# A change to a kernel

A Trainium2 kernel in Tile for eight cores. Each change is traced through the code before it is run; then its result is given, and at the end why.

## The inputs

From the reference program:

~~~python
kernel_name = 'mk_vit_tower_d1_tok_img512_r4_fbbe28'
~~~

The reference program's inputs, by name, type and shape, before any split over the cores:

~~~text
x: bfloat16 [8, 1, 128, 128]
L0_tok_W1_w: bfloat16 [128, 256]
L0_tok_W1_b: bfloat16 [128]
L0_tok_W1_sw: bfloat16 [128, 256]
L0_tok_W1_sb: bfloat16 [128]
L0_tok_W2_w: bfloat16 [128, 256]
L0_tok_W2_b: bfloat16 [128]
L0_tok_W2_sw: bfloat16 [128, 256]
L0_tok_W2_sb: bfloat16 [128]
L0_tok_W3_w: bfloat16 [128, 128]
L0_tok_W3_b: bfloat16 [128]
L0_tok_eps_in1: bfloat16 [256]
L0_tok_eps_out1: bfloat16 [128]
L0_tok_eps_in2: bfloat16 [256]
L0_tok_eps_out2: bfloat16 [128]
L0_attn_Wqkv: bfloat16 [384, 128]
L0_attn_bqkv: bfloat16 [384]
L0_attn_Wproj: bfloat16 [128, 128]
L0_attn_bproj: bfloat16 [128]
L0_ffn_ln_g: bfloat16 [128]
L0_ffn_ln_b: bfloat16 [128]
L0_ffn_wg_group: bfloat16 [128, 4]
L0_ffn_wg_inner: bfloat16 [4, 128, 8]
L0_ffn_W1: bfloat16 [4, 8, 128, 512]
L0_ffn_b1: bfloat16 [4, 8, 512]
L0_ffn_W2: bfloat16 [4, 8, 512, 128]
L0_ffn_b2: bfloat16 [4, 8, 128]
L0_ffn_gln_g: bfloat16 [4, 128]
L0_ffn_gln_b: bfloat16 [4, 128]
~~~

## The kernel

This version passes the check below. Lines that stand in the diff are not repeated here, as marked.

~~~python
import math
import ml_dtypes
import numpy as np
from concourse import bass, mybir
BF = mybir.dt.bfloat16
F32 = mybir.dt.float32
A = mybir.ActivationFunctionType
OP = mybir.AluOpType
AX = mybir.AxisListType
EPS = 1e-5
EPS2 = EPS * EPS / (1 + EPS)
def input_shard_spec():
    g = ("core_a", "core_b")
    return {
        "x": (("core_a", "core_b", "hbm"), None, None, None),
        "L0_ffn_W1": (g, "hbm", None, None),
        "L0_ffn_W2": (g, "hbm", None, None),
        "L0_ffn_b1": (g, "hbm", None),
        "L0_ffn_b2": (g, "hbm", None),
    }
def _hilo(a):
    hi = a.astype(ml_dtypes.bfloat16)
    lo = (a - hi.astype(np.float64)).astype(ml_dtypes.bfloat16)
    return hi, lo
def _consts():
    bf = ml_dtypes.bfloat16
    perm = np.zeros((128, 128))
    for i in range(64):
        perm[2 * i, 2 * i + 1] = -1.0
        perm[2 * i + 1, 2 * i] = 1.0
    pos = np.arange(64, dtype=np.float64)[:, None]
    div = np.exp(np.arange(0, 128, 2, dtype=np.float64) * (-math.log(10000.0) / 128))
    pe = np.stack([np.sin(pos * div), np.cos(pos * div)], -1).reshape(64, 128)
    h1, l1 = _hilo((pe - pe.mean(1, keepdims=True)).T)
    h2, l2 = _hilo(pe)
    c1 = np.concatenate([perm.T.astype(bf), h1, l1, np.concatenate([h2, l2], 0)], 1).astype(bf)
    fr = 1.0 / 10000.0 ** (np.arange(0, 16, 2, dtype=np.float64) / 16)
    th = np.outer(np.arange(64, dtype=np.float64), fr)
    idx = (np.arange(128) % 16) // 2
    m0 = np.arange(128) % 32 < 16
    cf = np.zeros((128, 132), np.float32)
    cf[:, 0:64] = np.cos(th)[:, idx].T
    cf[:, 64:128] = np.sin(th)[:, idx].T
    cf[:, 128] = 0.25 * m0
    cf[:, 129] = 0.25 * ~m0
    cf[:, 130] = np.where(m0, math.log(0.25), -200.0)
    cf[:, 131] = np.where(m0, -200.0, math.log(0.25))
    return c1, cf, np.eye(40, 32).astype(bf)
def kernel(tc, ins, outs):
    nc = tc.nc
    T, V, S, G, SP = nc.tensor, nc.vector, nc.scalar, nc.gpsimd, nc.sync
    out = outs[0]
    c1_d, cf_d, sel_d = [nc.inline_tensor(a, name=n) for a, n in zip(_consts(), ("c1", "cf", "sel"))]
    i_ = lambda n: ins["L0_" + n]
    col = lambda d: d.rearrange("(c p) -> p c", p=128)
    with (
        tc.manual_schedule(),
        tc.sbuf_pool(name="sb", bufs=1) as pool,
        tc.psum_pool(name="ps", bufs=1) as pp,
    ):
        def sb(shape, dt, name):
            return pool.tile(shape, dt, name=name)
        def mm(o, l, r, start=True, stop=True, **k):
            return T.matmul(o, l, r, start=start, stop=stop, **k)
        bc = lambda ap, n: ap.to_broadcast([128, n])
        zall = sb([128, 8, 64], BF, "zall")
# ... lines 67 to 81 stand in the diff
        cf = sb([128, 132], F32, "cf")
        w1 = sb([128, 256], BF, "w1")
        w2 = sb([128, 256], BF, "w2")
        sw1 = sb([128, 256], BF, "sw1")
        sw2 = sb([128, 256], BF, "sw2")
        eps = sb([128, 6], BF, "eps")
        bb = sb([128, 2], BF, "bb")
        sbb = sb([128, 2], BF, "sbb")
        w3 = sb([128, 128], BF, "w3")
        wqkv = sb([128, 3, 128], BF, "wqkv")
        wproj = sb([128, 128], BF, "wproj")
        bcols = sb([128, 5], BF, "bcols")
        wgi = sb([128, 4, 8], BF, "wgi")
        wgg = sb([128, 4], BF, "wgg")
        lng = sb([128, 2], BF, "lng")
        glng = sb([128, 4], BF, "glng")
        glnb = sb([40, 128], BF, "glnb")
        fw1 = sb([128, 4, 512], BF, "fw1")
        fw2 = sb([128, 4, 4, 128], BF, "fw2")
        fb1 = sb([128, 4, 4], BF, "fb1")
# ... lines 102 to 123 stand in the diff
        ld(lng[:, 1:2], col(i_("ffn_ln_b")))
        ld(wgi[:], i_("ffn_wg_inner").rearrange("g d e -> d g e"))
        ld(wgg[:], i_("ffn_wg_group")[:, :])
        ld(fw1[:], i_("ffn_W1").rearrange("a b d h -> d (a b) h"))
        ld(fb1[:], i_("ffn_b1").rearrange("a b (p c) -> p (a b) c", c=4))
        ld(fw2[:], i_("ffn_W2").rearrange("a b (p c) d -> p (a b) c d", c=4))
        ld(fb2[:], i_("ffn_b2").rearrange("a b d -> d (a b)"))
        ld(glng[:], i_("ffn_gln_g").rearrange("g d -> d g"))
        V.memset(glnb[:], 0.0)
# ... lines 133 to 147 stand in the diff
        V.memset(epsc[:, 2:3], 2.0**-60)
        epsr = sb([1, 2], F32, "epsr")
        V.memset(epsr[:, 0:1], EPS2)
# ... lines 151 to 156 stand in the diff
        V.memset(browb[:], 0.0)
        V.memset(browb[:, 36:40], -1e30)
        gwall = sb([128, 40], F32, "gwall")
        V.memset(gwall[:], 0.0)
        vblk = sb([128, 640], BF, "vblk")
        oblk = sb([128, 640], BF, "oblk")
        V.memset(vblk[:], 0.0)
        V.memset(oblk[:], 0.0)
        def blk(tl, s2):
            v = tl[s2 * 64 : s2 * 64 + 64, :].rearrange("p (a x) -> p a x", x=320)[:, :, s2 * 32 : s2 * 32 + 288]
            return v.rearrange("p a (t y) -> p a t y", y=144)[:, :, :, 0:16]
        for s2 in range(2):
            V.memset(blk(oblk, s2), 1.0)
        V.tensor_scalar(out=cen, in0=eye, scalar1=-1.0 / 128, scalar2=None, op0=OP.add)
        eye2 = sb([128, 64], BF, "eye2")
        V.tensor_tensor(out=eye2[:], in0=eye[:, 0:64], in1=eye[:, 64:128], op=OP.add)
        eyef = sb([128, 128], F32, "eyef")
# ... lines 174 to 279 stand in the diff
        V.tensor_tensor(out=km[:], in0=rot[:, 1, :], in1=rsm[:, 2, :], op=OP.mult)
# ... lines 281 to 333 stand in the diff
        rz = sb([128, 64], F32, "rz")
# ... lines 335 to 380 stand in the diff
            sems=7,
        ) as cc:
            inc = cc.remote_dma_broadcast_einops(zall[:], zT[:], remote_sem=cc.sems[0], repeat="R p f -> S p R f")
            cc.wait_inc(cc.sems[0], inc, acquire=[zall[:]])
            lg = sb([64, 5, 8], F32, "lg")
            lgf = lg[:].rearrange("p a b -> p (a b)")
            V.scalar_tensor_tensor(
                out=lgf[:, 0:32], in0=plr[:, 0:32], scalar=rn[:, 0:1], in1=browb[:, 0:32], op0=OP.mult, op1=OP.add
            )
# ... lines 390 to 396 stand in the diff
                    mm(pb1[:, e, c : c + 1], w1v[:, e, c, :], lng[:, 1:2])
            dm(6)
            m8 = sb([64, 5, 8], F32, "m8")
            for i in range(5):
                V.max(out=m8[:, i, :], in_=lg[:, i, :])
            dl = sb([64, 45], F32, "dl")
            V.tensor_tensor(
                out=dl[:, 0:40].rearrange("p (a b) -> p a b", a=5), in0=lg[:], in1=m8[:, :, 0:1].to_broadcast([64, 5, 8]),
                op=OP.subtract,
            )
            V.tensor_tensor(out=dl[:, 40:45], in0=m8[:, :, 1], in1=m8[:, :, 0], op=OP.subtract)
            ex = sb([64, 45], F32, "ex")
            S.activation(ex[:], dl[:], A.Exp)
            mk = sb([64, 5, 8], F32, "mk")
            V.tensor_tensor(out=mk[:], in0=lg[:], in1=m8[:, :, 1:2].to_broadcast([64, 5, 8]), op=OP.is_ge)
            fb1f = sb([128, 4, 4], F32, "fb1f")
            V.tensor_tensor(out=fb1f[:], in0=pb1, in1=fb1[:], op=OP.add)
            fb2f = sb([128, 4], F32, "fb2f")
            V.tensor_copy(fb2f[:], fb2[:])
            glngf = sb([128, 4], F32, "glngf")
            V.tensor_copy(glngf[:], glng[:])
            sm = sb([64, 5], F32, "sm")
            V.tensor_scalar(out=sm[:], in0=ex[:, 40:45], scalar1=1.0, scalar2=None, op0=OP.add)
            V.tensor_tensor(out=mk[:], in0=ex[:, 0:40].rearrange("p (a b) -> p a b", a=5), in1=mk[:], op=OP.mult)
            V.reciprocal(out=sm[:], in_=sm[:])
            wt = sb([64, 5, 8], BF, "wt")
            V.tensor_tensor(out=wt[:], in0=mk[:], in1=sm[:].unsqueeze(2).to_broadcast([64, 5, 8]), op=OP.mult)
            zf = zall[:].rearrange("p a b -> p (a b)")
# ... lines 425 to 438 stand in the diff
                else:
                    V.tensor_scalar(
# ... lines 441 to 456 stand in the diff
                    recs[e][:], se[:], remote_sem=cc.sems[2 + e], rearrange="R p S f -> S p R f"
                )
                cc.wait_inc(cc.sems[2 + e], inc, acquire=[recs[e][:]])
# ... lines 460 to 466 stand in the diff
            inc = cc.remote_dma_broadcast_einops(wall[:], wtT[:], remote_sem=cc.sems[1], repeat="R p f -> S p R f")
            cc.wait_inc(cc.sems[1], inc, acquire=[wall[:]])
            up(0, 3, False)
            up(1, 0, True)
            up(1, 1, False)
            up(1, 2, True)
            up(1, 3, False)
            down(0)
            up(2, 0, True)
            gates(0)
            up(2, 1, False)
            up(2, 2, True)
            send(0)
            down(1)
            up(2, 3, False)
            gates(1)
            up(3, 0, True)
            send(1)
            down(2)
            up(3, 1, False)
            gates(2)
            up(3, 2, True)
            send(2)
# ... lines 490 to 503 stand in the diff
                for h in range(2):
                    mm(py, cen, recs[e][:, h::2, :], start=False, stop=e == 3 and h == 1)
            sq3 = sb([128, 4, 64], BF, "sq3")
# ... lines 507 to 513 stand in the diff
            S.activation(r3[:], pv3, A.Ln, bias=epsc[:, 0:1])
            S.activation(r3[:], r3[:], A.Exp, scale=-0.5)
            tg = sb([128, 4, 64], BF, "tg")
            V.tensor_tensor(out=tg[:], in0=yg[:], in1=r3[:], op=OP.mult)
            for g in range(4):
                mm(res, tg[:, g, :], eye, start=False, stop=g == 3)
            fin = sb([64, 128], BF, "fin")
            V.scalar_tensor_tensor(out=fin[:], in0=fr[:], scalar=rn[:, 1:2], in1=res, op0=OP.mult, op1=OP.add)
# ... lines 522 to 524 stand in the diff
~~~

## The check

Each version is built for the chip and then run in the instruction-level simulator with its race detector on. The run must end, and the outputs must be finite and agree with the reference within bounds. A version can fail by a data race, a semaphore race, a deadlock, NaN or inf, wrong values, a read of memory that it has not written, or a refusal by the build. The simulator fills memory that was never written with NaN and refuses most reads of bytes that still belong to an earlier tile. Tile gives a tile its slot at its first write; tiles of one tag take their slots in the order in which the code first writes them, while other ready work may be reordered; a deadlock over slots is found when the kernel is built.

## Change 1, to the kernel above

~~~diff
--- before.py
+++ after.py
@@ -67,15 +67,11 @@
         wall = sb([40, 8, 64], BF, "wall")
         recs = [sb([128, 8, 64], BF, f"rec{e}") for e in range(4)]
         every = sb([64, 8, 128], BF, "every")
-        P0 = pp.tile([128, 512], F32, name="P0")
-        P1 = pp.tile([128, 512], F32, name="P1")
-        P2 = pp.tile([128, 512], F32, name="P2")
-        PS = pp.tile([128, 4, 512], F32, name="PS")
-        P7 = pp.tile([128, 512], F32, name="P7")
-        P3, P4, P5, P6 = (PS[:, k, :] for k in range(4))
-        P7 = P7[:]
-        hct = P0[:, 0:64]
-        res = P1[0:64, 0:128]
+        hct_ = pp.tile([128, 512], F32, name="hct")
+        res_ = pp.tile([128, 512], F32, name="res")
+        hct, res = hct_[:, 0:64], res_[0:64, 0:128]
+        def bank(pl, name, tag, bufs):
+            return pl.tile([128, 512], F32, name=name, tag=tag, bufs=bufs)
         xt = sb([8, 8, 256], BF, "xt")
         cc1 = sb([128, 640], BF, "cc1")
         cen, eye = cc1[:, 0:128], cc1[:, 128:256]
@@ -102,22 +98,30 @@
         fb2 = sb([128, 4], BF, "fb2")
         selt = sb([40, 4], BF, "selt")
         S.preload_act_table_set("natural_log_exp_and_others")
-        G.dma_start(out=eps[:, 4:5], in_=col(i_("tok_eps_out1")))
-        G.dma_start(out=eps[:, 5:6], in_=col(i_("tok_eps_out2")))
+        onesb = sb([128, 128], BF, "onesb")
+        V.memset(onesb[:], 1.0)
+        G.affine_select(
+            out=eye, in_=onesb[:], pattern=[[-1, 128]], compare_op=OP.is_equal, fill=0.0, base=0, channel_multiplier=1
+        )
+        G.dma_start(out=eps[:, 0:2], in_=col(i_("tok_eps_in1")))
+        G.dma_start(out=eps[:, 2:4], in_=col(i_("tok_eps_in2")))
+        for k in range(2):
+            G.dma_start(out=sbb[:, k : k + 1], in_=col(i_(f"tok_W{k + 1}_sb")))
+            G.dma_start(out=bb[:, k : k + 1], in_=col(i_(f"tok_W{k + 1}_b")))
+        G.dma_start(out=cc1[:, 256:640], in_=c1_d[:, :])
+        G.dma_start(out=bcols[:, 0:1], in_=col(i_("tok_W3_b")))
+        G.dma_start(out=bcols[:, 1:4], in_=col(i_("attn_bqkv")))
         ld = lambda o, i: SP.dma_start(out=o, in_=i)
-        ld(eps[:, 0:2], col(i_("tok_eps_in1")))
-        ld(eps[:, 2:4], col(i_("tok_eps_in2")))
+        ld(eps[:, 4:5], col(i_("tok_eps_out1")))
+        ld(eps[:, 5:6], col(i_("tok_eps_out2")))
         ld(xt[:].rearrange("b a (r c) -> b (a r) c", c=16), ins["x"][0, 0].rearrange("h (b c) -> b h c", c=16))
         ld(w1[:], i_("tok_W1_w")[:, :])
         ld(sw1[:], i_("tok_W1_sw")[:, :])
         ld(w2[:], i_("tok_W2_w")[:, :])
         ld(sw2[:], i_("tok_W2_sw")[:, :])
         ld(w3[:], i_("tok_W3_w")[:, :])
-        ld(bcols[:, 0:1], col(i_("tok_W3_b")))
         ld(wqkv[:], i_("attn_Wqkv").rearrange("(t p) c -> p t c", p=128))
-        ld(cc1[:, 256:640], c1_d[:, :])
         ld(cf[:], cf_d[:, :])
-        ld(bcols[:, 1:4], col(i_("attn_bqkv")))
         ld(wproj[:], i_("attn_Wproj")[:, :])
         ld(bcols[:, 4:5], col(i_("attn_bproj")))
         ld(lng[:, 0:1], col(i_("ffn_ln_g")))
@@ -133,15 +137,6 @@
         ld(glnb[32:36, :], i_("ffn_gln_b")[:, :])
         pid = SP.partition_id()
         ld(selt[:], sel_d[:, bass.ds(pid * 4, 4)])
-        onesb = sb([128, 128], BF, "onesb")
-        V.memset(onesb[:], 1.0)
-        G.affine_select(
-            out=eye, in_=onesb[:], pattern=[[-1, 128]], compare_op=OP.is_equal, fill=0.0, base=0, channel_multiplier=1
-        )
-        for k, n in enumerate(("tok_W1_b", "tok_W2_b")):
-            G.dma_start(out=bb[:, k : k + 1], in_=col(i_(n)))
-        for k, n in enumerate(("tok_W1_sb", "tok_W2_sb")):
-            G.dma_start(out=sbb[:, k : k + 1], in_=col(i_(n)))
         epsc = sb([128, 3], F32, "epsc")
         V.memset(epsc[:, 0:1], EPS)
         V.memset(epsc[:, 1:2], EPS2)
@@ -151,6 +146,8 @@
         V.memset(epsr[:, 1:2], EPS)
         onef = sb([1, 64], F32, "onef")
         V.memset(onef[:], 1.0)
+        onesn = sb([128, 64], BF, "onesn")
+        V.memset(onesn[:], -1.0)
         onesd = sb([128, 128], BF, "onesd")
         V.memset(onesd[:], 1.0 / 128)
         browb = sb([64, 40], F32, "browb")
@@ -174,106 +171,133 @@
         V.tensor_copy(eyef[:], eye)
         def dm(n):
             for _ in range(n):
-                mm(P2[:, 0:128], eye, eye)
-        dm(18)
+                mm(res_[:, 128:256], eye, eye)
+        pa_cm = tc.psum_pool(name="pa", bufs=1)
+        pa = pa_cm.__enter__()
+        dm(19)
         ab = sb([128, 6], F32, "ab")
-        V.scalar_tensor_tensor(out=ab[:], in0=eps[:], scalar=-1.0, in1=eps[:], op0=OP.mult, op1=OP.max)
-        S.activation(ab[:], ab[:], A.Ln, bias=epsc[:, 2:3])
-        S.activation(ab[:], ab[:], A.Exp, scale=-0.5)
-        S.preload_act_table_set("mish")
         fe = sb([128, 6], F32, "fe")
-        V.tensor_tensor(out=fe[:], in0=ab[:], in1=eps[:], op=OP.mult)
+        def noise(lo, hi):
+            V.scalar_tensor_tensor(
+                out=ab[:, lo:hi], in0=eps[:, lo:hi], scalar=-1.0, in1=eps[:, lo:hi], op0=OP.mult, op1=OP.max
+            )
+            S.activation(ab[:, lo:hi], ab[:, lo:hi], A.Ln, bias=epsc[:, 2:3])
+            S.activation(ab[:, lo:hi], ab[:, lo:hi], A.Exp, scale=-0.5)
+            V.tensor_tensor(out=fe[:, lo:hi], in0=ab[:, lo:hi], in1=eps[:, lo:hi], op=OP.mult)
+        noise(4, 6)
         deo = sb([128, 2, 128], BF, "deo")
         V.tensor_scalar(out=deo[:, 0, :], in0=eye, scalar1=fe[:, 4:5], scalar2=None, op0=OP.mult)
-        px = P7[:, 0:128].rearrange("p (c t) -> p c t", c=2)
+        V.tensor_scalar(out=deo[:, 1, :], in0=eye, scalar1=fe[:, 5:6], scalar2=None, op0=OP.mult)
+        px_ = bank(pa, "px", "w", 6)
+        px = px_[:, 0:128].rearrange("p (c t) -> p c t", c=2)
         for c in range(2):
             for k in range(8):
                 mm(px[:, c, k * 8 : k * 8 + 8], xt[:, k, c * 128 : (c + 1) * 128], eye[:8, :8])
         xT = sb([128, 2, 64], BF, "xT")
         V.tensor_copy(xT[:], px)
-        V.tensor_scalar(out=deo[:, 1, :], in0=eye, scalar1=fe[:, 5:6], scalar2=None, op0=OP.mult)
+        noise(0, 4)
+        S.preload_act_table_set("mish")
         wT = sb([128, 2, 2, 2, 128], BF, "wT")
-        def tr(dst, m, r):
-            d = dst[:, 0:256].rearrange("p (c h) -> p c h", c=2)
-            for c in range(2):
-                mm(d[:, c, :], m[:, c * 128 : (c + 1) * 128], r)
-            return d
-        a = tr(P3, w1, eye)
-        V.tensor_copy(wT[:, 0, 0], a)
-        dm(3)
-        a = tr(P4, sw1, deo[:, 0, :])
-        for c in range(2):
-            V.tensor_scalar(out=wT[:, 0, 1, c], in0=a[:, c, :], scalar1=fe[:, c : c + 1], scalar2=None, op0=OP.mult)
-        dm(1)
-        a = tr(P5, w2, eye)
-        S.activation(wT[:, 1, 0], a, A.Copy)
-        dm(1)
-        a = tr(P6, sw2, deo[:, 1, :])
-        for c in range(2):
-            S.activation(wT[:, 1, 1, c], a[:, c, :], A.Copy, scale=fe[:, 2 + c : 3 + c])
+        pgs = []
+        for j, (w, sw) in enumerate(((w1, sw1), (w2, sw2))):
+            for k, (m, rh) in enumerate(((w, eye), (sw, deo[:, j, :]))):
+                d = bank(pa, f"pw{j}{k}", "w", 6)[:, 0:256].rearrange("p (c h) -> p c h", c=2)
+                for c in range(2):
+                    mm(d[:, c, :], m[:, c * 128 : (c + 1) * 128], rh)
+                if k == 0:
+                    V.tensor_copy(wT[:, j, 0], d)
+                else:
+                    V.tensor_tensor(
+                        out=wT[:, j, 1], in0=d, in1=fe[:, 2 * j : 2 * j + 2].unsqueeze(2).to_broadcast([128, 2, 128]),
+                        op=OP.mult,
+                    )
+                if j == 0:
+                    dm(1)
         bn = sb([128, 2], F32, "bn")
-        V.tensor_tensor(out=bn[:], in0=fe[:, 4:6], in1=sbb[:], op=OP.mult)
-        V.tensor_tensor(out=bn[:], in0=bn[:], in1=bb[:], op=OP.add)
-        pg = P7[:, 128:256].rearrange("p (j t) -> p j t", j=2)
         for j in range(2):
+            V.scalar_tensor_tensor(
+                out=bn[:, j : j + 1], in0=sbb[:, j : j + 1], scalar=fe[:, 4 + j : 5 + j], in1=bb[:, j : j + 1],
+                op0=OP.mult, op1=OP.add,
+            )
+        for j in range(2):
+            g_ = bank(pa, f"pg{j}", "w", 6)[:, 0:64]
             for k in range(2):
                 for c in range(2):
-                    mm(pg[:, j, :], wT[:, j, k, c, :], xT[:, c, :], start=k + c == 0, stop=k + c == 2)
+                    mm(g_, wT[:, j, k, c, :], xT[:, c, :], start=k + c == 0, stop=k + c == 2)
+            pgs.append(g_)
         gate = sb([128, 64], F32, "gate")
-        S.activation(gate[:], pg[:, 0, :], A.Mish, bias=bn[:, 0:1])
+        S.activation(gate[:], pgs[0], A.Mish, bias=bn[:, 0:1])
         S.preload_act_table_set("natural_log_exp_and_others")
-        mm(P3[:, 0:256], w3[:], cc1[:, 0:256])
+        p3 = bank(pa, "p3", "w", 6)
+        mm(p3[:, 0:256], w3[:], cc1[:, 0:256])
         w3T = sb([128, 2, 128], BF, "w3T")
-        V.tensor_copy(w3T[:].rearrange("p a b -> p (a b)"), P3[:, 0:256])
+        V.tensor_copy(w3T[:].rearrange("p a b -> p (a b)"), p3[:, 0:256])
         mm(hct, eye, cc1[:, 384:448], stop=False)
         mm(hct, eye, cc1[:, 448:512], start=False, stop=False)
         mm(hct, cen, bc(bcols[:, 0:1], 64), start=False, stop=False)
         wqT = sb([128, 5, 128], BF, "wqT")
-        mm(P4[:, 0:256], wqkv[:, 0, :], cc1[:, 128:384])
-        mm(P5[:, 0:256], wqkv[:, 1, :], cc1[:, 128:384])
-        mm(P6[:, 0:128], wqkv[:, 2, :], eye)
+        pq = [bank(pa, f"pq{t}", "w", 6) for t in range(3)]
+        mm(pq[0][:, 0:256], wqkv[:, 0, :], cc1[:, 128:384])
+        mm(pq[1][:, 0:256], wqkv[:, 1, :], cc1[:, 128:384])
+        mm(pq[2][:, 0:128], wqkv[:, 2, :], eye)
         xi = sb([128, 64], BF, "xi")
-        V.scalar_tensor_tensor(out=xi[:], in0=pg[:, 1, :], scalar=bn[:, 1:2], in1=gate[:], op0=OP.add, op1=OP.mult)
+        V.scalar_tensor_tensor(out=xi[:], in0=pgs[1], scalar=bn[:, 1:2], in1=gate[:], op0=OP.add, op1=OP.mult)
         mm(hct, w3T[:, 0, :], xi[:], start=False)
-        V.tensor_copy(wqT[:, 0:2, :].rearrange("p a b -> p (a b)"), P4[:, 0:256])
+        V.tensor_copy(wqT[:, 0:2, :].rearrange("p a b -> p (a b)"), pq[0][:, 0:256])
+        pb = bank(pa, "pb", "w", 6)[:, 0:4].rearrange("p (a b) -> p a b", a=2)
+        for ty in range(2):
+            mm(pb[:, ty, :], cc1[:, 128 + ty * 128 : 256 + ty * 128], bcols[:, 1:3])
+        pw = bank(pa, "pw", "w", 6)
+        mm(pw[:, 0:256], wproj[:], cc1[:, 0:256])
+        pbr = bank(pa, "pbr", "w", 6)
+        mm(pbr[0:64, 0:32], bc(lng[:, 1:2], 64), wgi[:].rearrange("p a b -> p (a b)"))
+        pbm = sb([128, 3, 2], F32, "pbm")
+        S.activation(pbm[:, 2, :], pb[:, :, 1], A.Copy)
+        for t in range(2):
+            S.activation(pbm[:, t, :], pb[:, :, 0], A.Copy, scale=cf[:, 128 + t : 129 + t])
         hs = sb([128, 64], BF, "hs")
         V.tensor_copy(hs[:], hct)
         sq = sb([128, 64], BF, "sq")
         V.tensor_tensor(out=sq[:], in0=hs[:], in1=hs[:], op=OP.mult)
-        V.tensor_copy(wqT[:, 2:4, :].rearrange("p a b -> p (a b)"), P5[:, 0:256])
-        pv = P7[:, 256:320]
+        V.tensor_copy(wqT[:, 2:4, :].rearrange("p a b -> p (a b)"), pq[1][:, 0:256])
+        rbq = sb([128, 2, 64], BF, "rbq")
+        rbt = sb([128, 2, 2, 64], F32, "rbt")
+        for t in range(2):
+            for k in range(2):
+                G.tensor_scalar(
+                    out=rbt[:, t, k, :], in0=cf[:, k * 64 : k * 64 + 64], scalar1=pbm[:, t, k : k + 1], scalar2=None,
+                    op0=OP.mult,
+                )
+        G.tensor_tensor(out=rbq[:], in0=rbt[:, :, 0, :], in1=rbt[:, :, 1, :], op=OP.add)
+        pa_cm.__exit__(None, None, None)
+        pb_cm = tc.psum_pool(name="pb", bufs=1, reuse_waits="tile")
+        pbp = pb_cm.__enter__()
+        PS = pbp.tile([128, 4, 512], F32, name="PS")
+        pv = bank(pbp, "pv", "x", 1)[:, 0:64]
         mm(pv, onesd[:], sq[:])
-        pqk = P3[:, 0:256].rearrange("p (a b t) -> p a b t", a=2, b=2)
+        pqk_ = bank(pbp, "pqk", "y", 1)
+        pqk = pqk_[:, 0:256].rearrange("p (a b t) -> p a b t", a=2, b=2)
         for qk in range(2):
             for ty in range(2):
                 mm(pqk[:, ty, qk, :], wqT[:, 2 * qk + ty, :], hs[:])
-        S.activation(wqT[:, 4, :], P6[:, 0:128], A.Copy)
+        dm(4)
         lnv = sb([128, 64], F32, "lnv")
         rsm = sb([128, 3, 64], F32, "rsm")
         S.activation(lnv[:], pv, A.Ln, bias=epsc[:, 0:1])
         S.activation(rsm[:, 2, :], lnv[:], A.Exp, scale=-0.5)
         for t in range(2):
             S.activation(rsm[:, t, :], lnv[:], A.Exp, scale=-0.5, bias=cf[:, 130 + t : 131 + t])
-        pb = P7[:, 320:324].rearrange("p (a b) -> p a b", a=2)
-        for ty in range(2):
-            mm(pb[:, ty, :], cc1[:, 128 + ty * 128 : 256 + ty * 128], bcols[:, 1:3])
-        pbm = sb([128, 3, 2], F32, "pbm")
-        for t in range(2):
-            V.tensor_scalar(out=pbm[:, t, :], in0=pb[:, :, 0], scalar1=cf[:, 128 + t : 129 + t], scalar2=None, op0=OP.mult)
-        V.tensor_copy(pbm[:, 2, :], pb[:, :, 1])
         rt = sb([128, 2, 2, 64], F32, "rt")
         cs = cf[:, 0:128].rearrange("p (a b) -> p a b", a=2)
         V.tensor_tensor(out=rt[:], in0=pqk, in1=cs.unsqueeze(2).to_broadcast([128, 2, 2, 64]), op=OP.mult)
+        rbk0 = sb([128, 64], F32, "rbk0")
+        rbk = sb([128, 64], F32, "rbk")
+        V.tensor_scalar(out=rbk0[:], in0=cf[:, 0:64], scalar1=pbm[:, 2, 0:1], scalar2=None, op0=OP.mult)
         rot = sb([128, 2, 64], F32, "rot")
         V.tensor_tensor(out=rot[:], in0=rt[:, 0], in1=rt[:, 1], op=OP.add)
-        rb0 = sb([128, 3, 64], F32, "rb0")
-        rb = sb([128, 3, 64], BF, "rb")
-        def rbias(i):
-            V.tensor_scalar(out=rb0[:, i, :], in0=cf[:, 0:64], scalar1=pbm[:, i, 0:1], scalar2=None, op0=OP.mult)
-            V.scalar_tensor_tensor(
-                out=rb[:, i, :], in0=cf[:, 64:128], scalar=pbm[:, i, 1:2], in1=rb0[:, i, :], op0=OP.mult, op1=OP.add
-            )
-        rbias(2)
+        V.scalar_tensor_tensor(
+            out=rbk[:], in0=cf[:, 64:128], scalar=pbm[:, 2, 1:2], in1=rbk0[:], op0=OP.mult, op1=OP.add
+        )
         km = sb([128, 64], F32, "km")
         kr = sb([128, 64], BF, "kr")
         qm = sb([128, 2, 64], BF, "qm")
@@ -281,53 +305,61 @@
         V.tensor_tensor(
             out=qm[:], in0=rot[:, 0, :].unsqueeze(1).to_broadcast([128, 2, 64]), in1=rsm[:, 0:2, :], op=OP.mult
         )
-        V.tensor_tensor(out=kr[:], in0=km[:], in1=rb[:, 2, :], op=OP.add)
-        rbias(0)
-        rbias(1)
+        V.tensor_tensor(out=kr[:], in0=km[:], in1=rbk[:], op=OP.add)
         qmf = qm[:].rearrange("p a b -> p (a b)")
-        rbq = rb[:, 0:2, :].rearrange("p a b -> p (a b)")
-        dm(4)
+        rbqf = rbq[:].rearrange("p a b -> p (a b)")
+        dm(8)
         pn = lambda s: PS[:, s, 0:64]
         pt = lambda s: PS[(s % 2) * 64 : (s % 2) * 64 + 64, s, 128:256]
         rows = lambda s: slice(32 * s, 32 * s + 32)
         for s in range(4):
             mm(pn(s), qmf[rows(s), :], kr[rows(s), :], stop=False, tile_position=(32 * s, 0))
         for s in range(4):
-            mm(pn(s), rbq[rows(s), :], kr[rows(s), :], start=False, tile_position=(32 * s, 0))
+            mm(pn(s), rbqf[rows(s), :], kr[rows(s), :], start=False, tile_position=(32 * s, 0))
         aT = sb([128, 2, 64], BF, "aT")
         V.tensor_tensor(
             out=aT[:], in0=hs[:].unsqueeze(1).to_broadcast([128, 2, 64]),
             in1=rsm[:, 2, :].unsqueeze(1).to_broadcast([128, 2, 64]), op=OP.mult,
         )
-        mx = sb([128, 4], F32, "mx")
+        S.activation(wqT[:, 4, :], pq[2][:, 0:128], A.Copy)
+        wpT = sb([128, 2, 128], BF, "wpT")
+        S.activation(wpT[:].rearrange("p a b -> p (a b)"), pw[:, 0:256], A.Copy)
+        S.activation(browb[:, 0:32], pbr[0:64, 0:32], A.Copy)
+        mx = sb([128, 4], BF, "mx")
         V.reduce_max(out=mx[:], in_=PS[:, :, 0:64], axis=AX.X)
+        pvv = bank(pbp, "pvv", "x", 1)
+        mm(pvv[:, 0:128], aT[:].rearrange("p a b -> p (a b)"), wqT[:, 4, :])
+        for s2 in range(2):
+            src = pvv[s2 * 64 : s2 * 64 + 64, 0:128].rearrange("p (a x t d) -> p a x t d", a=2, x=2, t=2)[:, :, s2]
+            S.activation(blk(vblk, s2), src, A.Copy)
+        mm(hct, cen, bc(bcols[:, 4:5], 64), start=False, stop=False, skip_group_check=True)
+        mm(hct, wpT[:, 0, :], bc(bcols[:, 3:4], 64), start=False, stop=False, skip_group_check=True)
+        dm(4)
         for s in range(4):
             mm(pt(s), kr[rows(s), :], qmf[rows(s), :], stop=False, tile_position=(32 * s, 64 * (s % 2)))
         for s in range(4):
-            mm(pt(s), kr[rows(s), :], rbq[rows(s), :], start=False, stop=False, tile_position=(32 * s, 64 * (s % 2)))
-        nmx = sb([128, 4], F32, "nmx")
-        V.tensor_scalar(out=nmx[:], in0=mx[:], scalar1=-1.0, scalar2=None, op0=OP.mult)
+            mm(pt(s), kr[rows(s), :], rbqf[rows(s), :], start=False, stop=False, tile_position=(32 * s, 64 * (s % 2)))
         dmx = sb([128, 4, 128], BF, "dmx")
+        V.tensor_tensor(
+            out=dmx[:], in0=eye.unsqueeze(1).to_broadcast([128, 4, 128]), in1=mx[:].unsqueeze(2).to_broadcast([128, 4, 128]),
+            op=OP.mult,
+        )
+        dm(4)
         for s in range(4):
-            V.tensor_scalar(out=dmx[:, s, :], in0=eye, scalar1=nmx[:, s : s + 1], scalar2=None, op0=OP.mult)
-        mm(P7[:, 384:512], aT[:].rearrange("p a b -> p (a b)"), wqT[:, 4, :])
-        for s2 in range(2):
-            src = P7[s2 * 64 : s2 * 64 + 64, 384:512].rearrange("p (a x t d) -> p a x t d", a=2, x=2, t=2)[:, :, s2]
-            S.activation(blk(vblk, s2), src, A.Copy)
-        for s in range(4):
-            mm(pt(s), onesb[:, 0:64], dmx[:, s, :], start=False, tile_position=(0, 64 * (s % 2)))
-        mm(P2[:, 128:384], wproj[:], cc1[:, 0:256])
+            mm(pt(s), onesn[:], dmx[:, s, :], start=False, tile_position=(0, 64 * (s % 2)))
         pT = sb([128, 2, 2, 64], BF, "pT")
         for s2 in range(2):
             S.activation(
                 pT[s2 * 64 : s2 * 64 + 64].rearrange("p a t q -> p a (t q)"),
                 PS[s2 * 64 : s2 * 64 + 64, s2::2, 128:256], A.Exp,
             )
-        wpT = sb([128, 2, 128], BF, "wpT")
-        V.tensor_copy(wpT[:].rearrange("p a b -> p (a b)"), P2[:, 128:384])
-        mm(hct, cen, bc(bcols[:, 4:5], 64), start=False, stop=False, skip_group_check=True)
-        mm(hct, wpT[:, 0, :], bc(bcols[:, 3:4], 64), start=False, stop=False, skip_group_check=True)
-        po = P7[:, 0:128].rearrange("p (k q) -> p k q", k=2)
+        mm(res, eye2[:], cc1[:, 512:640], stop=False)
+        for b in (0, 4):
+            mm(res, bc(bcols[:, b : b + 1], 64), eye, start=False, stop=False)
+        mm(res, bc(bcols[:, 3:4], 64), wpT[:, 1, :], start=False, stop=False)
+        mm(res, xi[:], w3T[:, 1, :], start=False, stop=False)
+        po_ = bank(pbp, "po", "y", 1)
+        po = po_[:, 0:128].rearrange("p (k q) -> p k q", k=2)
         for k, bl in ((1, oblk), (0, vblk)):
             for j in range(4):
                 mm(po[:, k, :], bl[:, j * 128 : (j + 1) * 128], pT[:, j // 2, j % 2, :], start=j == 0, stop=j == 3)
@@ -335,46 +367,45 @@
         V.reciprocal(out=rz[:], in_=po[:, 1, :])
         oT = sb([128, 64], BF, "oT")
         V.tensor_tensor(out=oT[:], in0=po[:, 0, :], in1=rz[:], op=OP.mult)
-        mm(res, eye2[:], cc1[:, 512:640], stop=False)
-        for b in (0, 4):
-            mm(res, bc(bcols[:, b : b + 1], 64), eye, start=False, stop=False)
-        mm(res, bc(bcols[:, 3:4], 64), wpT[:, 1, :], start=False, stop=False)
-        mm(res, xi[:], w3T[:, 1, :], start=False, stop=False)
-        mm(P2[0:64, 384:416], bc(lng[:, 1:2], 64), wgi[:].rearrange("p a b -> p (a b)"))
+        dm(6)
         mm(hct, wpT[:, 0, :], oT[:], start=False, skip_group_check=True)
         mm(res, oT[:], wpT[:, 1, :], start=False, stop=False)
         gsc = sb([128, 1], F32, "gsc")
         V.tensor_scalar(out=gsc[:], in0=lng[:, 0:1], scalar1=(1 + EPS) ** -0.5, scalar2=None, op0=OP.mult)
+        V.tensor_copy(gwall[:, 32:36], wgg[:])
         V.tensor_scalar(
             out=gwall[:, 0:32], in0=wgi[:].rearrange("p a b -> p (a b)"), scalar1=gsc[:], scalar2=None, op0=OP.mult
         )
-        V.tensor_copy(gwall[:, 32:36], wgg[:])
-        V.tensor_copy(browb[:, 0:32], P2[0:64, 384:416])
-        pvn = P0[0:64, 128:130]
+        pb_cm.__exit__(None, None, None)
+        pc_cm = tc.psum_pool(name="pc", bufs=1, reuse_waits="tile")
+        pc = pc_cm.__enter__()
+        hbank = lambda n: bank(pc, n, "h", 3)
+        ybank = lambda n: bank(pc, n, "y", 3)
+        pvn = ybank("pvn")[0:64, 0:2]
         mm(pvn, onef[:], epsr[:], stop=False)
         sq2 = sb([128, 64], BF, "sq2")
         S.activation(sq2[:], hct, A.Square)
         hs2 = sb([128, 64], F32, "hs2")
         V.tensor_copy(hs2[:], hct)
-        pv2 = P7[:, 128:192]
-        dm(3)
+        pv2 = ybank("pv2")[:, 0:64]
+        dm(4)
         mm(pv2, onesd[:], sq2[:])
         mm(pvn, sq2[:], onesd[:, 0:2], start=False)
         r2 = sb([128, 64], F32, "r2")
         rn = sb([64, 2], F32, "rn")
         S.activation(r2[:], pv2, A.Ln, bias=epsc[:, 1:2])
+        S.activation(rn[:], pvn, A.Ln)
         S.activation(r2[:], r2[:], A.Exp, scale=-0.5)
-        S.activation(rn[:], pvn, A.Ln)
         S.activation(rn[:], rn[:], A.Exp, scale=-0.5)
+        plr = ybank("plr")[0:64, 0:40]
+        mm(plr, hs2[:], gwall[:])
+        pfr = hbank("pfr")[0:64, 0:128]
+        mm(pfr, hs2[:], eyef[:])
         zT = sb([128, 64], BF, "zT")
         V.scalar_tensor_tensor(out=zT[:], in0=hs2[:], scalar=gsc[:], in1=r2[:], op0=OP.mult, op1=OP.mult)
-        plr = P0[0:64, 192:232]
-        mm(plr, hs2[:], gwall[:])
-        mm(P3[0:64, 0:128], hs2[:], eyef[:])
         fr = sb([64, 128], F32, "fr")
-        S.activation(fr[:], P3[0:64, 0:128], A.Copy)
-        G.tensor_copy(sb([128, 2], F32, "fence0")[:], bb[:])
-        G.tensor_copy(sb([128, 2], F32, "fence1")[:], sbb[:])
+        S.activation(fr[:], pfr, A.Copy)
+        G.tensor_copy(sb([128, 2], F32, "fence0")[:], bcols[:, 1:3])
         with tc.collective(
             replica_groups=[list(range(8))],
             shared_outs=[zall[:], wall[:], every[:]] + [r[:] for r in recs],
@@ -390,7 +421,7 @@
             V.scalar_tensor_tensor(
                 out=lgf[:, 32:40], in0=plr[:, 32:40], scalar=rn[:, 1:2], in1=browb[:, 32:40], op0=OP.mult, op1=OP.add
             )
-            pb1 = P7[:, 200:216].rearrange("p (e c) -> p e c", e=4)
+            pb1 = hbank("pb1")[:, 0:16].rearrange("p (e c) -> p e c", e=4)
             w1v = fw1[:].rearrange("p e (h c) -> p e c h", c=4)
             for e in range(4):
                 for c in range(4):
@@ -425,14 +456,9 @@
             wf = wall[:].rearrange("p a b -> p (a b)")
             iwb = sb([128, 4, 512], BF, "iwb")
             hb = [[sb([128, 512], BF, f"h{e}_{c}") for c in range(4)] for e in range(4)]
-            hbank = [P3, P4, P5]
-            ybank = [P2[:], P6, P7, P2[:]]
-            cnt = [0]
-            def nxt():
-                cnt[0] += 1
-                return hbank[(cnt[0] - 1) % 3]
+            ys = {}
             def up(e, c, on_act):
-                ph = nxt()
+                ph = hbank(f"ph{e}{c}")[:]
                 mm(ph, w1v[:, e, c, :], zf)
                 if on_act:
                     S.activation(hb[e][c][:], ph, A.Relu, bias=fb1f[:, e, c : c + 1])
@@ -441,16 +467,17 @@
                         out=hb[e][c][:], in0=ph, scalar1=fb1f[:, e, c : c + 1], scalar2=0.0, op0=OP.add, op1=OP.max
                     )
             def down(e):
+                ys[e] = ybank(f"py{e}")[:]
                 for c in range(4):
-                    mm(ybank[e], fw2[:, e, c, :], hb[e][c][:], start=c == 0, stop=c == 3)
+                    mm(ys[e], fw2[:, e, c, :], hb[e][c][:], start=c == 0, stop=c == 3)
             def gates(e):
-                pi = nxt()
+                pi = hbank(f"pi{e}")[:]
                 mm(pi, selt[:, e : e + 1].to_broadcast([40, 128]), wf)
                 S.activation(iwb[:, e, :], pi, A.Copy)
             def send(e):
                 se = sb([128, 8, 64], BF, f"se{e}")
                 V.scalar_tensor_tensor(
-                    out=se[:].rearrange("p a b -> p (a b)"), in0=ybank[e], scalar=fb2f[:, e : e + 1], in1=iwb[:, e, :],
+                    out=se[:].rearrange("p a b -> p (a b)"), in0=ys[e], scalar=fb2f[:, e : e + 1], in1=iwb[:, e, :],
                     op0=OP.add, op1=OP.mult,
                 )
                 inc = cc.remote_dma_broadcast_einops(
@@ -460,7 +487,7 @@
             up(0, 0, True)
             up(0, 1, True)
             up(0, 2, True)
-            pwt = P0[0:40, 256:320]
+            pwt = ybank("pwt")[0:40, 0:64]
             mm(pwt, wt[:].rearrange("p a b -> p (a b)"), eye[:64, :64])
             wtT = sb([40, 64], BF, "wtT")
             V.tensor_copy(wtT[:], pwt)
@@ -490,14 +517,14 @@
             up(3, 3, False)
             gates(3)
             down(3)
-            pgb = P0[:, 256:512].rearrange("p (g t) -> p g t", g=4)
+            pgb = hbank("pgb")[:, 0:256].rearrange("p (g t) -> p g t", g=4)
             gwb = sb([128, 4, 64], F32, "gwb")
             for g in range(4):
                 mm(pgb[:, g, :], eye[0:40, 32 + g : 33 + g].to_broadcast([40, 128]), wtT[:])
             for g in range(4):
                 S.activation(gwb[:, g, :], pgb[:, g, :], A.Copy, scale=glngf[:, g : g + 1])
             send(3)
-            py = P3[:, 0:256].rearrange("p (g t) -> p g t", g=4)
+            py = hbank("pyc")[:, 0:256].rearrange("p (g t) -> p g t", g=4)
             mm(py, cen, zT[:].unsqueeze(1).to_broadcast([128, 4, 64]), stop=False)
             mm(py, cen, bc(lng[:, 1:2], 256), start=False, stop=False)
             for e in range(4):
@@ -507,7 +534,7 @@
             S.activation(sq3[:], py, A.Square)
             yg = sb([128, 4, 64], F32, "yg")
             V.tensor_tensor(out=yg[:], in0=py, in1=gwb[:], op=OP.mult)
-            pv3 = P4[:, 0:256].rearrange("p (g t) -> p g t", g=4)
+            pv3 = hbank("pv3")[:, 0:256].rearrange("p (g t) -> p g t", g=4)
             mm(res, wtT[:], glnb[:], start=False, stop=False)
             mm(pv3, onesd[:], sq3[:])
             r3 = sb([128, 4, 64], F32, "r3")
@@ -522,3 +549,4 @@
             inc = cc.remote_dma_broadcast_einops(every[:], fin[:], remote_sem=cc.sems[6], repeat="R p f -> S p R f")
             cc.wait_inc(cc.sems[6], inc, acquire=[every[:]])
             SP.dma_start(out=out.rearrange("b t d -> t b d"), in_=every[:])
+        pc_cm.__exit__(None, None, None)
~~~

### Trace

1. The diff, in order.
- Hunk 1: banks P0 to P7 go. `hct_` and `res_` keep one bank each; `bank()` makes one-bank tiles by tag.
- Hunk 2: `onesb`, the `affine_select` into `eye` and small loads move between the gpsimd and SP queues.
- Hunk 3: those same lines leave their old places.
- Hunk 4: `onesn` (-1.0, bf16) is added.
- Hunk 5: `dm` now writes `res_[:, 128:256]` instead of `P2[:, 0:128]`. Pool `pa` has tag "w" with 6 bufs; `noise` is split; the rotary bias for q goes to gpsimd. Pool `pb` opens with `PS` (4 banks), "x" and "y".
- Hunk 6: `mx` becomes bf16, `dmx` is one multiply, the copies of `pq[2]`, `pw`, `pbr` come late, and the `res` starters move before `po`.
- Hunk 7: `dm(6)` is added before the `oT` matmuls; pool `pc` has tags "h" and "y", 3 bufs each; one fence remains.
- Hunks 8 to 13: expert tiles use `hbank`/`ybank` instead of fixed banks; `pc` closes at the end.

2. Bank count. `hct_` 1 + `res_` 1 + `pa` 6 = 8. `pb`: 4 + 1 + 1 = 6, again 8 in all. `pc`: 3 + 3 = 6, again 8. Each 128×512 fp32 tile is 2 KiB per partition, so one bank. PSUM is exactly full and fits.

3. Loads. Does every moved load still write before its read? `bcols[:, 0:1]`, `bcols[:, 1:4]`, `cc1[:, 256:640]`, `eps[:, 0:4]`, `sbb` and `bb` are all written under the same names ahead of their uses. `eps[:, 4:6]` comes on SP and `noise(4, 6)` reads it afterwards. `eye` is `cc1[:, 128:256]`, disjoint from columns 256:640. Tile supplies the waits. Closed.

4. Noise. `noise(4, 6)` fills `fe[:, 4:6]` before `deo`; `noise(0, 4)` fills the rest before `wT[:, j, 1]` reads `fe[:, 2*j : 2*j+2]`. Both stand before the `mish` preload, and the log/exp set is preloaded again after the gate. The q bias on gpsimd reads only `cf`, `pbm` and `rbt`, all SBUF, so the ban on gpsimd reaching PSUM is respected.

5. Tag "w" by hand, with 6 slots: px 0, pw00 1, pw01 2, pw10 3, pw11 4, pg0 5, pg1 0, p3 1, pq0 2, pq1 3, pq2 4; pb, pw and pbr reuse the slots of pg0, pg1 and p3. The `xT` copy frees px before pg1. The `wT` reads free 1 to 4; the gate frees pg0 before pb; `xi` frees pg1 before pw; the `w3T` copy frees p3 before pbr. No tile needs a slot whose last reader follows it in the code. This part runs.

6. Late reads. `pq[2]`, `pw` and `pbr` are read by ScalarE after `pa_cm.__exit__`, and after `pv`, `pqk` and `pn(s)` write the new pool. With `reuse_waits="tile"`, a new tile should wait for the older tile in its bank. Is there a cycle? `pn` waiting on `wpT` and `browb` closes nothing, since those copies need nothing from `pn`. If `pv` lies over `pq[2]`, the `pv` matmul waits for the copy into `wqT[:, 4, :]`, which stands on ScalarE after `S.activation(lnv[:], pv, ...)`, and that would be a cycle. If `pqk` lies there instead there is none. Which bank `pv` gets is placement by the builder, and the lines do not show it. This stays a possibility, not a certainty.

7. Softmax. `mx` in bf16 is only a shift: `onesn` times `dmx` subtracts the same `mx` from numerator and denominator (`oblk` and `vblk` share `pT`). Rounding the maximum cancels. `dmx` is a bf16 diagonal times a bf16 column stored as fp32, and the product is exact. The signs agree: the old code used +1 with `nmx`, the new -1 with `mx`. No fault here.

8. `dm` and the `res` bank. `mm` defaults to `start=True`, so each `mm(res_[:, 128:256], eye, eye)` begins a group. `res` is `res_[0:64, 0:128]`, the same 2 KiB bank and quadrants 0 and 1. The output of `dm` covers all 128 partitions, so all four quadrants. The Trainium skill's PSUM page says a starting matmul clears the written-bits over the whole bank in every quadrant written, not only its own columns, and a later matmul without the start flag then overwrites where the bit is clear. Disjoint columns are no protection.

9. Is a `dm` issued while `res` is open? The starters are `mm(res, eye2[:], cc1[:, 512:640], stop=False)`, then the two bias columns, the projected bias and `xi`/`w3T`, all before `po`. After `po` comes `dm(6)`, six starting matmuls in that bank. The very next accumulation there is `mm(res, oT[:], wpT[:, 1, :], start=False, stop=False)`. Before `dm(6)`, columns 0:128 have their bits set; after it they are clear; so that matmul replaces the position table, the biases and the `xi` term with the attention projection alone. TensorE keeps its matmuls in program order, so no schedule escapes it.

10. Again later: `dm(4)` stands before `mm(pv2, ...)`, and `dm(6)` inside the collective. Then `mm(res, wtT[:], glnb[:], start=False, ...)` meets clear bits and drops the attention term too. The `tg` matmuls then add to that. At `fin`, `res` holds only the gated bias and `tg`, so the uncentred residual stream is gone from `fin`. The earlier `dm(19)`, the `dm(4)`, `dm(8)` and other calls before `eye2` are harmless, because `res` is not yet open. In the old code `dm` wrote `P2` and `res` sat in `P1`, so no such clearing existed.

11. `hct` by the same test: its bank `hct_` receives only `hct` matmuls, so its sums survive, and `fr`, `zT` and routing are sound. Nothing becomes NaN, since every byte of `res` read was written.

12. Tag "y" in `pc`: pvn 0, pv2 1, plr 2, pwt 1, py0 0, py1 2, py2 1, py3 0. `send(0)` reads py0 before `down(3)` writes py3, and `wtT` reads pwt before py2. Tag "h" tiles are each read right after being written; `pb1` is read by `fb1f` before `ph02` takes its slot. Closed.

13. Ranking. The lost sums in `res` follow on every schedule and, if no check stops the run first, reach every output as finite numbers of the wrong size. The cycle of step 6 would be met earlier, at build, but hinges on an unseen placement. A check on a group opened inside an open group is conceivable; the `skip_group_check` flags on `hct` hint at one, but its extent is not shown. The forecast is finite output that misses the reference.

Verdict before the run: it gives wrong values (chance of passing: 5 in 100).

### Result

The version deadlocked.

~~~text
concourse.bass_interp.DeadlockException: Deadlock detected!
Core 0, ins I-334, BassTilePoolBoundary (release boundary of pool pa) from kernel.py::272 deadlocked waiting for instruction I-388, InstActivation from kernel.py::324 to complete in instruction I-334
Core 0, ins I-334, BassTilePoolBoundary (release boundary of pool pa) from kernel.py::272 deadlocked waiting for instruction I-391, InstActivation from kernel.py::327 to complete in instruction I-334
Core 0, ins I-334, BassTilePoolBoundary (release boundary of pool pa) from kernel.py::272 deadlocked waiting for instruction I-390, InstActivation from kernel.py::326 to complete in instruction I-334
Core 0, ins I-334, BassTilePoolBoundary (release boundary of pool pa) from kernel.py::272 deadlocked waiting for instruction I-773, BassTileRelease from test.py::544 to start in instruction I-334
Core 0, ins I-334, BassTilePoolBoundary (release boundary of pool pa) from kernel.py::272 deadlocked waiting for instruction I-776, BassTileRelease from test.py::544 to start in instruction I-334
Core 0, ins I-335, BassTilePoolBoundary (alloc boundary of pool pb) from kernel.py::274 deadlocked waiting for instruction I-334, BassTilePoolBoundary (release boundary of pool pa) from kernel.py::272 to start in instruction I-335
Core 0, ins I-340, InstMatmult from kernel.py::64 deadlocked waiting for instruction I-335, BassTilePoolBoundary (alloc boundary of pool pb) from kernel.py::274 to complete in instruction I-340
Core 0, ins I-342, InstMatmult from concourse/ker
~~~

## Trying a fix

The release boundary of `pa` (I-334, line 272) waits for three ScalarE copies traced after `pa_cm.__exit__`: I-388, I-390 and I-391, lines 324, 326 and 327, reading `pq[2]`, `pw` and `pbr`. The alloc boundary of `pb` (I-335) waits for I-334, and matmul I-340 waits for I-335. ScalarE is in order and must first read `pv`, which needs that new pool: a cycle whatever the bank, unlike step 6. I-773 and I-776 are likely releases of those tiles; the message is cut. The place of the three copies after `pa_cm.__exit__` set it off. All readers must precede the exit; moving only them keeps the three pools. No other printed pool has a late reader. Steps 8 to 10 find a separate fault, mended too: `dm` clears the open `res` bank's bits, so three calls get other banks.

~~~diff
--- before.py
+++ after.py
@@ -170,7 +170,7 @@
         eyef = sb([128, 128], F32, "eyef")
         V.tensor_copy(eyef[:], eye)
-        def dm(n):
+        def dm(n, o=res_):
             for _ in range(n):
-                mm(res_[:, 128:256], eye, eye)
+                mm(o[:, 128:256], eye, eye)
         pa_cm = tc.psum_pool(name="pa", bufs=1)
         pa = pa_cm.__enter__()
@@ -270,4 +270,8 @@
                 )
         G.tensor_tensor(out=rbq[:], in0=rbt[:, :, 0, :], in1=rbt[:, :, 1, :], op=OP.add)
+        S.activation(wqT[:, 4, :], pq[2][:, 0:128], A.Copy)
+        wpT = sb([128, 2, 128], BF, "wpT")
+        S.activation(wpT[:].rearrange("p a b -> p (a b)"), pw[:, 0:256], A.Copy)
+        S.activation(browb[:, 0:32], pbr[0:64, 0:32], A.Copy)
         pa_cm.__exit__(None, None, None)
         pb_cm = tc.psum_pool(name="pb", bufs=1, reuse_waits="tile")
@@ -322,8 +326,4 @@
             in1=rsm[:, 2, :].unsqueeze(1).to_broadcast([128, 2, 64]), op=OP.mult,
         )
-        S.activation(wqT[:, 4, :], pq[2][:, 0:128], A.Copy)
-        wpT = sb([128, 2, 128], BF, "wpT")
-        S.activation(wpT[:].rearrange("p a b -> p (a b)"), pw[:, 0:256], A.Copy)
-        S.activation(browb[:, 0:32], pbr[0:64, 0:32], A.Copy)
         mx = sb([128, 4], BF, "mx")
         V.reduce_max(out=mx[:], in_=PS[:, :, 0:64], axis=AX.X)
@@ -368,5 +368,5 @@
         oT = sb([128, 64], BF, "oT")
         V.tensor_tensor(out=oT[:], in0=po[:, 0, :], in1=rz[:], op=OP.mult)
-        dm(6)
+        dm(6, pvv)
         mm(hct, wpT[:, 0, :], oT[:], start=False, skip_group_check=True)
         mm(res, oT[:], wpT[:, 1, :], start=False, stop=False)
@@ -388,6 +388,7 @@
         hs2 = sb([128, 64], F32, "hs2")
         V.tensor_copy(hs2[:], hct)
-        pv2 = ybank("pv2")[:, 0:64]
-        dm(4)
+        pv2_ = ybank("pv2")
+        pv2 = pv2_[:, 0:64]
+        dm(4, pv2_)
         mm(pv2, onesd[:], sq2[:])
         mm(pvn, sq2[:], onesd[:, 0:2], start=False)
@@ -422,10 +423,11 @@
                 out=lgf[:, 32:40], in0=plr[:, 32:40], scalar=rn[:, 1:2], in1=browb[:, 32:40], op0=OP.mult, op1=OP.add
             )
-            pb1 = hbank("pb1")[:, 0:16].rearrange("p (e c) -> p e c", e=4)
+            pb1_ = hbank("pb1")
+            pb1 = pb1_[:, 0:16].rearrange("p (e c) -> p e c", e=4)
             w1v = fw1[:].rearrange("p e (h c) -> p e c h", c=4)
             for e in range(4):
                 for c in range(4):
                     mm(pb1[:, e, c : c + 1], w1v[:, e, c, :], lng[:, 1:2])
-            dm(6)
+            dm(6, pb1_)
             m8 = sb([64, 5, 8], F32, "m8")
             for i in range(5):
~~~

Every reader of a `pa` tile now precedes its exit, and the moved copies need nothing from `pb`, so the cycle opens. PSUM stays at eight banks. The redirected `dm` calls write columns 128:256 of `pvv`, `pv2_` and `pb1_`, whose banks hold no open sum, and the slot order is unchanged; `res` keeps its bits. The remaining risk is how pool boundaries treat the two unnamed releases, and the later boundaries of `pb` and `pc`, which have not been reached. Chance of passing: 77 in 100.

The patched version passed the check.

The run confirms the two mends together, not on a chip. The `dm` hunks were not run alone, so the clearing in `res` is shown by the rule, not by a run. The patch cures the deadlock and gives up the late place of three copies, which now precede the `pv` readers on ScalarE; tiles in a pool still open would keep it. "All readers must precede the exit" is too strong: a late reader not queued behind work that needs `pb` closes no ring.

## Why change 1 failed

The rule comes from the message: the new pool's allocation boundary waits for the old pool's release boundary, and that one waits for the three late readers of the old pool's tiles. The printed part of the message ends before it shows what those ScalarE copies wait for; that they stand behind the first read of `pv`, which closes the ring, is read from the code. Before the change, `P6` and the other banks lived in one pool with no boundary to cross.

The PSUM page gives the rule for the second fault: a starting matmul clears the written-bits of its whole bank in the quadrants it writes. `P2` kept `dm` away from `res` in `P1`.

On a chip. The build stops while the instructions are being ordered, so no program exists and nothing reaches a chip.

The trace in hindsight. Step 6 found the right lines, then assumed that `reuse_waits="tile"` on `pb` makes each new tile wait only for the older tile in its bank, so that the cycle hung on where `pv` lands. That meaning was never checked, and the message shows boundaries of whole pools. The claim that the `pn` wait "closes nothing" is true, since nothing ahead of the copies on ScalarE needs `pn`. Reads after `pa_cm.__exit__`, queued behind a `pv` reader, pointed to the ring before the run, and step 13 ranked it below a value fault that is only met later. Three smaller slips did not bear on the result: step 1 has `onesb` and the `affine_select` change queues, but they stay on VectorE and gpsimd and only stand earlier in the code; step 7 says `dmx` is stored as fp32, but it is declared `BF` (the product with a 0/1 diagonal is exact in bf16 all the same), and step 1 counts 13 hunks where the diff has 14, the last of which closes `pc`.

The second fault, in steps 8 to 10, was never met by a run. The PSUM page supports it. The patched version does not have it: the three `dm` calls that fall while `res` is open write the banks of `pvv`, `pv2_` and `pb1_`, and the default target `res_` serves only calls before `res` opens.

To carry over. When fixed PSUM banks are split into pools opened and closed in sequence under a manual schedule, list every read of a closed pool's tiles that comes after its exit, and check whether that read, or an earlier instruction on its engine, depends on a tile of the next pool, directly or through another engine.
